# A change to a kernel

A Trainium2 kernel in raw Bass. Each change is traced through the code before it is run; then its result is given, and at the end why.

## The inputs

The reference program's inputs, by name, type and shape:

~~~text
x: float32 [6250, 128]
src: int32 [100000]
dst: int32 [100000]
edge_attr_16: float32 [100000, 16]
edge_type_8: int32 [100000]
edge_weight1: float32 [100000, 1]
L0_gnn_W_l: float32 [128, 128]
L0_gnn_b_l: float32 [128]
L0_gnn_W_r: float32 [128, 128]
L1_gnn_weight: float32 [8, 128, 128]
L1_gnn_bias: float32 [128]
L2_gnn_W: float32 [5, 256, 256]
L2_gnn_w_ih: float32 [768, 256]
L2_gnn_w_hh: float32 [768, 256]
L2_gnn_b_ih: float32 [768]
L2_gnn_b_hh: float32 [768]
L2_gnn_l0_w: float32 [256, 384]
L2_gnn_l0_b: float32 [256]
L2_gnn_l1_w: float32 [128, 256]
L2_gnn_l1_b: float32 [128]
L3_gnn_eW1: float32 [272, 128]
L3_gnn_eb1: float32 [128]
L3_gnn_eW2: float32 [128, 128]
L3_gnn_eb2: float32 [128]
L3_gnn_nW1: float32 [256, 128]
L3_gnn_nb1: float32 [128]
L3_gnn_nW2: float32 [128, 128]
L3_gnn_nb2: float32 [128]
~~~

## The kernel

This version passes the check below. Parts that the changes do not touch are left out, as marked.

~~~python
import math
from contextlib import ExitStack
import concourse.bass as bass
from concourse import mybir
F32 = mybir.dt.float32
I32 = mybir.dt.int32
ALU = mybir.AluOpType
ACT = mybir.ActivationFunctionType
AX = mybir.AxisListType
D = 128
LANES = 125
TILES = 50
NODES = LANES * TILES
# ... lines 14 to 18 left out
SLOT = 128
WIDE = TILES * SLOT
# ... lines 21 to 81 left out
STATE = 2 * D
# ... lines 83 to 94 left out
        self.count, self.unroll, self.before, self.after = count, unroll, before, after
# ... lines 96 to 109 left out
    def wait(self, eng, sem, i, off, per=1):
# ... lines 111 to 131 left out
        state=[dram("state0", (NODES, STATE)), dram("state1", (NODES, STATE))],
# ... lines 133 to 192 left out
    now = [x * y for x, y in zip(signs_of_level(level // 2), signs_of_level(level))]
# ... lines 194 to 222 left out
def sort_edges(nc, K, T, scattered, src, dst, edge_attr, edge_type, edge_weight):
    with ExitStack() as c:
        def sb(name, shape, dt=F32):
            return c.enter_context(nc.sbuf_tensor(name, shape, dt))
        sem = semaphores(nc, c)
        L, C = SLOT, COLS
        FIVE = 5
# ... lines 230 to 255 left out
        before = sb("before", [128, 128])
# ... lines 257 to 259 left out
        first, end, last = sb("first", [128, TILES]), sb("end", [128, TILES]), sb("last", [128, TILES])
# ... lines 261 to 291 left out
        turned = [c.enter_context(nc.psum_tensor(f"turned{q}", [128, 512], F32)) for q in range(2)]
# ... lines 293 to 529 left out
        def _(dve):
# ... lines 531 to 545 left out
            def buckets(k):
# ... lines 547 to 554 left out
                for t in range(SIGNED // FIVE):
                    for n in range(FIVE):
                        col = slice(t * FIVE + n, t * FIVE + n + 1)
# ... lines 558 to 804 left out
    return bass.RuntimeValue.of_register_unchecked(eng.to_reg(value)).with_bounds(min_val=low, max_val=high)
class Turn:
    def __init__(self, eng, rnd, i, rounds=1, visits=CHUNKS):
        self.eng, self.rnd, self.i, self.visits = eng, rnd, i, visits
        self.first = i if isinstance(i, int) else None
# ... lines 810 to 820 left out
    def has(self, b, back=0):
        return self.first is None or 0 <= 2 * self.first + b - LAG - back < TILES
    def place(self, b, back=0):
        return self.two + (b - LAG - back)
    def place_in_round(self, b, back=0):
        return 2 * self.i + (b - LAG - back)
# ... lines 827 to 846 left out
def turns(eng, rnd, body, rounds=1, tail=0, visits=CHUNKS):
# ... lines 848 to 854 left out
def numbers_of(nc, eng, kind, table, at, n, high):
    _, values = nc.values_load_multi_w_load_instructions(
        table[0:1, bass.ds(at, n)], engines=[kind], min_val=0, max_val=high,
        skip_runtime_bounds_check_because="the sort on the chip makes only numbers of the 50 tiles")
    return values
PE, DVE, ACTE, SPE = (mybir.EngineType.PE, mybir.EngineType.DVE, mybir.EngineType.Activation, mybir.EngineType.SP)
def columns_of_places(nc, eng, kind, K, turn, b, table="slot_col1", high=(TILES - 1) * SLOT):
    now, back = turn.has(b), turn.has(b, 1)
# ... lines 863 to 879 left out
def gather_rows(pool, K, S, table, width, word, rnd, gathered=GATHERED):
# ... lines 881 to 891 left out
def relay_rows(nc, sp, K, S, rnd, gathered=GATHERED, visited=CHUNKS):
    halves = -(-gathered // HALF)
    def landed(half):
        q, turn = half % (RING // HALF), RING // HALF
# ... lines 896 to 912 left out
        self.K, self.T, self.loaded, self.done = K, T, loaded, done
# ... lines 914 to 929 left out
def rows_of(nc, pe, K, turn, h, need_at=0):
# ... lines 931 to 938 left out
        last = pe.matmul(slots[k][0:LANES, 0:width], K["onehot"][:, h % ONEHOTS, k, :], rows[:, bass.ds(at[k], width)],
                         start=True, stop=True)
# ... lines 941 to 943 left out
def sum_half(nc, pe, K, S, prod, turn, h, width, scaled=None):
# ... lines 945 to 949 left out
def build_onehots(dve, K, S, q, cols, numbers=None):
# ... lines 951 to 953 left out
def build_first(dve, K, S, numbers=None):
# ... lines 955 to 965 left out
def add_half(nc, dve, K, S, prod, turn, h, added_to, numbers=None):
# ... lines 967 to 969 left out
def phase(nc, name):
    c = ExitStack()
    def sb(n, shape, dt=F32):
        return c.enter_context(nc.sbuf_tensor(f"{name}_{n}", shape, dt))
# ... lines 974 to 976 left out
    def bank(n):
        return c.enter_context(nc.psum_tensor(f"{name}_{n}", [128, 512], F32))
# ... lines 979 to 1002 left out
def layer0(nc, K, T, late, x, w_l, b_l, w_r, rel_weight):
    c, sb, sem, bank = phase(nc, "l0")
    with c:
# ... lines 1006 to 1008 left out
        xs, x1 = sb("xs", [LANES, D]), sb("x1", [LANES, D])
# ... lines 1010 to 1027 left out
        S = GatherSems(sem, "g")
        loaded, ones_set, zeroed = sem("loaded"), sem("ones_set"), sem("zeroed")
# ... lines 1030 to 1041 left out
        agg, state = K["agg"], K["state"]
        ahalves = halves_of(agg)
        FIRST = D // 2 + 1
        def sums(col, n=FIRST):
# ... lines 1046 to 1074 left out
        def _(pe):
# ... lines 1076 to 1092 left out
            def body(turn):
                if turn.first == 2:
                    count_far()
                for b in range(2):
                    now, back = columns_of_places(nc, pe, PE, K, turn, b)
# ... lines 1098 to 1127 left out
        def _(act):
            table = T["rel"].rearrange("(p t r) f -> p t (r f)", p=LANES, r=RELS)
            def body(turn):
                for b in range(2):
                    now, back = columns_of_places(nc, act, ACTE, K, turn, b)
# ... lines 1133 to 1155 left out
                            tile = numbers_of(nc, act, ACTE, K["slot_tile1"], turn.place_in_round(b, 1), 1, TILES - 1)[0]
# ... lines 1157 to 1181 left out
        def _(dve):
            def count_far():
# ... lines 1184 to 1242 left out
                dve.sem_inc(cells_ok, 1)
            def body(turn):
                if turn.first == 2:
                    count_far()
                for b in range(2):
                    now, back = columns_of_places(nc, dve, DVE, K, turn, b)
# ... lines 1249 to 1289 left out
            dve.sem_inc(S.added, CREDIT)
            dve.wait_ge(loaded, 16 * 12)
            turns(dve, 0, body)
class GatedWeights:
    def __init__(self, sb, sem, bank, K, w_ih, w_hh, b_ih, b_hh, l0_w, l1_w):
        self.K, self.biases = K, (b_ih, b_hh)
# ... lines 1296 to 1312 left out
        self.loaded, self.tr_ok, self.tr_used = sem("w_loaded"), sem("w_tr_ok"), sem("w_tr_used")
    def load(self, nc, sp):
        for (name, w, t), r in zip(self.plan, self.raw):
            sp.dma_start(r, w.rearrange("(q p) k -> p q k", p=128)).then_inc(self.loaded, 16)
        with nc.allow_non_contiguous_dma(reason="a few biases by partition"):
            for b, r in zip(self.biases, self.b_raw):
                sp.dma_start(r[:], b.rearrange("(q p) -> p q", p=128)).then_inc(self.loaded, 16)
    def transpose(self, pe):
        pe.wait_ge(self.loaded, 16 * 6)
        for n, (blocks, _) in enumerate(self.jobs):
            if n >= 2:
                pe.wait_ge(self.tr_used, n - 1)
            for j, block in enumerate(blocks):
                last = pe.transpose(self.tr[n % 2][:, j * 128:(j + 1) * 128], block, self.K["ident"][:])
            last.then_inc(self.tr_ok, 1)
# ... lines 1328 to 1331 left out
    def add_biases(self, dve):
        dve.wait_ge(self.loaded, 16 * 6)
# ... lines 1334 to 1336 left out
def layer1(nc, K, T, late, bias, w_ih, w_hh, b_ih, b_hh, l0_w, l1_w):
    c, sb, sem, bank = phase(nc, "l1")
    with c:
# ... lines 1340 to 1346 left out
        S = GatherSems(sem, "g")
        gated = GatedWeights(sb, sem, bank, K, w_ih, w_hh, b_ih, b_hh, l0_w, l1_w)
        loaded, zeros_made, zeroed, scaled = sem("loaded"), sem("zeros_made"), sem("zeroed"), sem("scaled")
# ... lines 1350 to 1352 left out
        agg, state = K["agg"], K["state"]
        def sums(col):
            return agg[0:LANES, bass.ds(col, D)]
        @block.sync
        def _(sp):
            sp.dma_start(bias_all[:], bias.rearrange("(a f) -> a f", a=1).to_broadcast([LANES, D]))\
                .then_inc(loaded, 16)
# ... lines 1360 to 1375 left out
        def _(pe):
            pe.sem_inc(S.summed, CREDIT)
# ... lines 1378 to 1391 left out
        def _(act):
            state_rows = T["state"][0].rearrange("(p t) w -> p t w", p=LANES)
            x2_rows = T["x2"].rearrange("(p t) f -> p t f", p=LANES)
# ... lines 1395 to 1400 left out
            def body(turn):
                for b in range(2):
                    now, _ = columns_of_places(nc, act, ACTE, K, turn, b)
                    for n in range(4):
                        if turn.chunks():
                            scale(turn, 4 * b + n)
                        if n == 1 and now is not None:
                            norm.deviation(act, K, turn.place(b))
                            act.copy(sums(now), K["zeros"][0:LANES, 0:D])
                            act.copy(state[:, bass.ds(now + WIDE, SLOT)], K["zeros"][:, 0:SLOT]).then_inc(cleared, 1)
                        if n == 2 and now is not None:
                            act.wait_ge(tr_ok, turn.place(b) + 1)
                            act.copy(state[:, bass.ds(now, LANES)], tr[:, 0:LANES]).then_inc(kept, 1)
                            odd = (b + 1) % 2
                            tile = numbers_of(nc, act, ACTE, K["slot_tile1"], turn.place_in_round(b), 1, TILES - 1)[0]
                            act.wait_ge(x2_ok, turn.place(b) + 1)
                            act.dma_start(x2_rows[:, bass.ds(tile, 1), :].rearrange("p t f -> p (t f)"), x2[:, odd, :])\
                                .then_inc(stored[odd], 16)
                            act.dma_start(state_rows[:, bass.ds(tile, 1), 0:D].rearrange("p t f -> p (t f)"),
                                          x2[:, odd, :]).then_inc(stored[odd], 16)
# ... lines 1421 to 1423 left out
        def _(dve):
            def body(turn):
                for b in range(2):
                    now, _ = columns_of_places(nc, dve, DVE, K, turn, b)
                    for n in range(4):
                        if turn.chunks():
                            add_half(nc, dve, K, S, prod, turn, 4 * b + n,
                                     lambda col, p: (sums(col), p[0:LANES, 0:D]), numbers)
                        if n == 0 and now is not None:
                            step = Steps(dve, sum_step, turn.place(b) * 2)
                            dve.wait_ge(S.added, turn.chunk(b * GROUP) + CREDIT)
                            step(dve.tensor_tensor(y[:], sums(now), bias_all[:], ALU.add))
                            step(dve.scalar_tensor_tensor(y[:], y[:], 0.0, state[0:LANES, bass.ds(now + WIDE, D)],
                                                          ALU.max, ALU.add))
                            norm.moments(dve, y[:], turn.place(b))
                        if n == 1 and now is not None:
                            odd = (b + 1) % 2
                            if turn.has(b, 2):
                                dve.wait_ge(stored[odd], (turn.pair + (b - 2)) * 32)
                            norm.scaled(dve, x2[:, odd, :], y[:], turn.place(b)).then_inc(x2_ok, 1)
            dve.memset(zero_rows[:], 0.0).then_inc(zeros_made, 1)
            dve.sem_inc(S.added, CREDIT)
# ... lines 1446 to 1448 left out
            dve.wait_ge(loaded, 16)
            turns(dve, 0, body)
            gated.add_biases(dve)
def layer2(nc, K, T, late, w, l0_b, l1_b, e_w1, e_b1, rounds):
    c, sb, sem, bank = phase(nc, "l2")
    with c:
        raw, wt = sb("w_raw", [128, 2, STATE]), sb("w_t", [128, 2, STATE])
        gr, gz, u, ng, dd, new = (sb(n, [128, 2, SLOT]) for n in ("gr", "gz", "u", "ng", "dd", "new"))
# ... lines 1457 to 1459 left out
        xs, xt, hid = sb("xs", [LANES, 2, D]), sb("xt", [D, SLOT]), sb("hid", [D, 2, SLOT])
        y, x3, x3t = sb("y", [LANES, D]), sb("x3", [LANES, 2, D]), sb("x3t", [D, SLOT])
# ... lines 1462 to 1466 left out
        S = GatherSems(sem, "g")
        raw_in, tr_ok, wt_ok, prod_ok, comb_ok = (
            sem(n) for n in ("w_raw_in", "w_tr_ok", "w_t_ok", "w_prod_ok", "w_comb_ok"))
        rh_ps, nz_ps = sem("rh_ps"), sem("nz_ps")
        r_ok, z_ok, u_step, u_ok, n_ok = sem("r_ok"), sem("z_ok"), sem("u_step"), sem("u_ok"), sem("n_ok")
        new_step, new_ok, kept, cleared = sem("new_step"), sem("new_ok"), sem("kept"), sem("cleared")
        rows_ps_ok, row_ok, stored = sem("rows_ps_ok"), sem("row_ok"), [sem("stored0"), sem("stored1")]
        loaded, xs_in = sem("loaded"), [sem("xs_in0"), sem("xs_in1")]
        xt_ps_ok, xt_ok, hid_ps_ok, hid_ok, y_ps_ok, y_step = (
            sem(n) for n in ("xt_ps_ok", "xt_ok", "hid_ps_ok", "hid_ok", "y_ps_ok", "y_step"))
        x3_ok, x3t_ps_ok, x3t_ok, proj_ps_ok, proj_ok = (
            sem(n) for n in ("x3_ok", "x3t_ps_ok", "x3t_ok", "proj_ps_ok", "proj_ok"))
        x3_kept, col_out = sem("x3_kept"), [sem("col_out0"), sem("col_out1")]
# ... lines 1480 to 1482 left out
        state, agg = halves_of(K["state"]), halves_of(K["agg"])
        w_comb, w_hh = K["w_comb"], K["w_hh_t"]
        r_b, h_b, n_b, z_b = (b[:, k * STATE:(k + 1) * STATE].rearrange("p (s n) -> p s n", s=2)
                              for b, k in ((rh, 0), (rh, 1), (nz, 0), (nz, 1)))
        xt_ps, x3t_ps, y_ps = (trs[:, k * SLOT:(k + 1) * SLOT] for k in range(3))
# ... lines 1488 to 1494 stand in the diff
        STORED = 16 * PAIRS
        def nodes(col):
            return bass.ds(col, LANES)
        @block.sync
        def _(sp):
            with nc.allow_non_contiguous_dma(reason="a few biases by partition"):
                sp.dma_start(b0[:], l0_b.rearrange("(q p) -> p q", p=128)).then_inc(loaded, 16)
            sp.dma_start(b1[:], l1_b.rearrange("(a f) -> a f", a=1).to_broadcast([LANES, D])).then_inc(loaded, 16)
            for k in range(2):
                sp.dma_start(w_edge[:, k, :], e_w1[k * D:(k + 1) * D, :]).then_inc(loaded, 16)
            sp.dma_start(b_edge[:], e_b1.rearrange("(a f) -> a f", a=1)).then_inc(loaded, 16)
# ... lines 1506 to 1510 left out
            for rnd in range(LAST):
# ... lines 1512 to 1515 left out
            relay_rows(nc, sp, K, S, LAST, NEAR, NEAR_VISITS)
# ... lines 1517 to 1519 left out
        def _(pool):
            for rnd in range(rounds):
                table = T["state"][rnd % 2]
                if rnd > 0:
                    for q in range(2):
                        pool.wait_ge(stored[q], rnd * STORED + 16)
                gather_rows(pool, K, S, table, STATE, 0, rnd, NEAR)
# ... lines 1527 to 1538 stand in the diff
                pe.wait_ge(S.added, rnd * NEAR_VISITS + CREDIT)
                for s in range(2):
                    for m in range(2):
                        last = pe.transpose(combined[3][:, (m * 2 + s) * 128:(m * 2 + s + 1) * 128],
                                            raw[:, s, m * 128:(m + 1) * 128], K["ident"][:])
                last.then_inc(tr_ok, 1)
                pe.wait_ge(wt_ok, rnd + 1)
                for s in range(2):
                    for h in range(2):
                        for m in range(2):
                            last = pe.matmul(combined[2 * s + h][:, 0:GATES // 2], wt[:, m, s * 128:(s + 1) * 128],
# ... lines 1550 to 1566 left out
            def dense_half(turn, b, part, rnd):
# ... lines 1568 to 1572 left out
                for j in range(STRIP_PART):
                    at = (part * STRIP_PART + j) * LANES
                    for q in range(2):
                        last = pe.matmul(slots[j][0:LANES, :], counts[:, q, at:at + LANES], sources[:, q, :],
# ... lines 1577 to 1597 stand in the diff
                def body(turn):
                    for b in range(2):
                        now, _ = columns_of_places(nc, pe, PE, K, turn, b)
# ... lines 1601 to 1614 stand in the diff
            pe.sem_inc(S.summed, CREDIT)
            pe.wait_ge(need_made, 1)
# ... lines 1617 to 1622 stand in the diff
                    odd = (b + 1) % 2
# ... lines 1624 to 1630 stand in the diff
                                pe.wait_ge(proj_ok, turn.place_in_round(b, 2))
                            for s in range(2):
                                for k in range(3):
                                    v = xt[:, 0:LANES] if k == 2 else new[:, k, 0:LANES]
# ... lines 1635 to 1647 stand in the diff
                            pe.matmul(proj_ps[0:LANES, 0, :], K["ones"][0:1, 0:LANES], b_edge[:],
# ... lines 1649 to 1670 stand in the diff
        @block.scalar
        def _(act):
            def combine(rnd):
                act.wait_ge(tr_ok, rnd + 1)
                act.copy(wt[:].rearrange("p m s -> p (m s)"), combined[3][:]).then_inc(wt_ok, 1)
                act.wait_ge(prod_ok, rnd + 1)
                for s in range(2):
                    for h in range(2):
                        last = act.copy(w_comb[:, s, h * GATES // 2:(h + 1) * GATES // 2],
                                        combined[2 * s + h][:, 0:GATES // 2])
# ... lines 1681 to 1687 stand in the diff
                    act.wait_ge(agg_ps_ok, place + 1)
                    act.copy(agg_t[:, :, 0:LANES], agg_ps[:, :, 0:LANES]).then_inc(agg_t_ok, 1)
                    act.copy(agg[0:LANES, :, bass.ds(col, SLOT)],
                             K["zeros"][0:LANES, None, :].to_broadcast([LANES, 2, SLOT])).then_inc(cleared, 1)
                if n == 1:
                    act.wait_ge(rh_ps, place + 1)
                    act.activation(gr[:, 0, 0:LANES], r_b[:, 0, 0:LANES], ACT.Sigmoid, bias=K["b_rz"][:, 0:1])
                    act.activation(gr[:, 1, 0:LANES], r_b[:, 1, 0:LANES], ACT.Sigmoid, bias=K["b_rz"][:, 1:2])\
                        .then_inc(r_ok, 1)
                if n == 2:
                    act.wait_ge(nz_ps, place + 1)
# ... lines 1699 to 1705 stand in the diff
            strips = T["dense"][0:CELLS].rearrange("(t p w) a -> p t (w a)", p=LANES, w=STRIP_WIDE)
            def load_pair(rnd, pair):
                table = T["state"][rnd % 2].rearrange("(t p) w -> p t w", p=LANES)
                if not isinstance(pair, int) or rnd * DENSE_HALVES + 2 * pair > 0:
                    act.wait_ge(dsummed, 2 * pair + rnd * DENSE_HALVES)
                act.dma_start(sources[:], table[:, bass.ds(2 * pair, 2), :]).then_inc(dloaded, 16)
                act.dma_start(counts, strips[:, bass.ds(2 * pair, 2), :]).then_inc(dloaded, 16)
            def load_next(turn, b, rnd):
                if turn.first == 0 and b == 0 or not turn.parts(b):
# ... lines 1715 to 1721 left out
            x2_rows, col_rows = (T[n].rearrange("(p t) f -> p t f", p=LANES) for n in ("x2", "xcol"))
            for rnd in range(LAST):
                into = T["state"][(rnd + 1) % 2].rearrange("(p t) w -> p t w", p=LANES)
                def body(turn):
                    for b in range(2):
                        now, back = columns_of_places(nc, act, ACTE, K, turn, b)
# ... lines 1728 to 1738 stand in the diff
                                tile = numbers_of(nc, act, ACTE, K["slot_tile1"], turn.place_in_round(b, 1), 1,
                                                  TILES - 1)[0]
# ... lines 1741 to 1748 stand in the diff
            def last_body(turn):
                for b in range(2):
                    now, back = columns_of_places(nc, act, ACTE, K, turn, b)
# ... lines 1752 to 1774 stand in the diff
                            act.wait_ge(proj_ps_ok, place + 1)
                            act.wait_ge(col_out[odd], (turn.i + (b - 3)) * 16 + 16)
                            act.copy(colrow[:, odd, :], proj_ps[0:LANES, 1, :])
                            act.copy(K["agg"][0:LANES, bass.ds(old, D)], proj_ps[0:LANES, 0, :]).then_inc(proj_ok, 1)
# ... lines 1779 to 1796 stand in the diff
        @block.vector
        def _(dve):
            def into(col, p):
                return agg[0:LANES, :, bass.ds(col, D)], p[0:LANES].rearrange("p (s n) -> p s n", s=2)
# ... lines 1801 to 1810 left out
            def dense_half(turn, b, part):
                parity = (turn.parity(4 * b + 3) + 1) % 2 if len(turn.parts(b)) == 1 else part
                cols = numbers_of(nc, dve, DVE, K["slot_col1"], FIRST_STRIP + part * STRIP_PART, STRIP_PART,
# ... lines 1814 to 1817 left out
                for j in range(STRIP_PART):
                    dve.wait_ge(dadded, number * STRIP_PART + (j + CREDIT))
                    sums, of = into(cols[j], slots_of(prod, parity)[j])
                    dve.tensor_tensor(sums, sums, of, ALU.add).then_inc(dadded, 1)
            def gate(turn, n, b, col):
                place = turn.place(b)
                if n == 1:
                    dve.wait_ge(r_ok, place + 1)
                    dve.scalar_tensor_tensor(u[:, 0, 0:LANES], h_b[:, 0, 0:LANES], K["b_n"][:, 1, 0:1],
                                             gr[:, 0, 0:LANES], ALU.add, ALU.mult)
                    dve.scalar_tensor_tensor(u[:, 1, 0:LANES], h_b[:, 1, 0:LANES], K["b_n"][:, 1, 1:2],
# ... lines 1829 to 1835 stand in the diff
                    old = state[:, :, nodes(col)]
                    step = Steps(dve, new_step, place * 2)
                    dve.wait_ge(n_ok, place + 1)
                    step(dve.tensor_tensor(dd[:, :, 0:LANES], old, ng[:, :, 0:LANES], ALU.subtract))
                    step(dve.tensor_tensor(dd[:, :, 0:LANES], dd[:, :, 0:LANES], gz[:, :, 0:LANES], ALU.mult))
                    dve.tensor_tensor(new[:, :, 0:LANES], dd[:, :, 0:LANES], ng[:, :, 0:LANES], ALU.add)\
                        .then_inc(new_ok, 1)
            def body(turn):
                for b in range(2):
                    now, _ = columns_of_places(nc, dve, DVE, K, turn, b)
                    for n in range(4):
                        if turn.chunks(4 * b + n):
                            near_half(turn, b, n, numbers)
                        if now is not None:
                            gate(turn, n, b, now)
# ... lines 1851 to 1858 left out
            dve.wait_ge(masked, 2)
            dve.tensor_single_scalar(code[:, border], code[:, border], own, ALU.subtract).then_inc(masked, 1)
            need = K["visits"][NEED_PART:NEED_PART + 1, :]
            dve.tensor_single_scalar(need[:, NEED_NEAR:NEED_NEAR + NEAR_VISITS // HALF],
# ... lines 1863 to 1868 stand in the diff
            dve.sem_inc(col_out[0], 16)
            dve.sem_inc(col_out[1], 16)
            dve.tensor_copy(numbers[:, 0:SLOT], K["iota_row"][:]).then_inc(numbered, 1)
            dve.wait_ge(numbered, 1)
            build_first(dve, K, S, numbers)
            with dve.Fori(0, LAST) as rnd:
                turns(dve, rnd, body, rounds, visits=NEAR_VISITS)
                dve.wait_ge(cleared, rnd * TILES + TILES)
            def last_body(turn):
                for b in range(2):
                    now, _ = columns_of_places(nc, dve, DVE, K, turn, b)
                    odd = (b + 1) % 2
# ... lines 1881 to 1898 stand in the diff
def edge_mlp(nc, K, T, late, row_in, e_w1, e_w2, e_b2, n_w1, n_b1, n_w2, n_b2, out):
    c, sb, sem, bank = phase(nc, "l3")
    with c:
        HALVES = CHUNKS // HALF
        W = HALF * D
# ... lines 1904 to 1912 left out
        pre1, hid, hid_t = sb("pre1", [128, W]), sb("hid", [128, 2, W]), sb("hid_t", [D, 2, HALF * SLOT])
# ... lines 1914 to 1921 left out
        loaded, zeroed = sem("loaded"), sem("zeroed")
# ... lines 1923 to 1925 left out
        hid_ps_ok, pre1_ok, hid_ok = sem("hid_ps_ok"), sem("pre1_ok"), sem("hid_ok")
# ... lines 1927 to 1929 left out
        hidn_ps_ok, hidn_ok, yn_ps_ok, y_step = sem("hidn_ps_ok"), sem("hidn_ok"), sem("yn_ps_ok"), sem("y_step")
        x4_ok, stored = sem("x4_ok"), [sem("stored0"), sem("stored1")]
        block = c.enter_context(nc.Block())
        source_rows = K["agg"][0:LANES, 0:WIDE]
        x3_rows, x3t = K["agg"][0:LANES, WIDE:2 * WIDE], K["state"][:, WIDE:2 * WIDE]
        sums = K["state"]
        line = Pipeline(HALVES, DEEP, LEAD, 4 * NODE_LAG - 1)
        number, exists, wait_half, run = line.number, line.exists, line.wait, line.run
        def place(i, off, n, back=0):
            k = off // 4 - NODE_LAG - back
            if off % 4 != n or (i is None and not 0 <= k < TILES):
                return None
            return k if i is None else i * (DEEP // 4) + k
        def node_column(eng, kind, k):
            return numbers_of(nc, eng, kind, K["slot_col2"], k, 1, (TILES - 1) * SLOT)[0]
# ... lines 1945 to 1948 left out
        def _(sp):
# ... lines 1950 to 1968 left out
            for k in range(HALF):
                sp.dma_start(w_attr[k * REC2 + 2:(k + 1) * REC2, k * D:(k + 1) * D], e_w1[2 * D:2 * D + ATTR, :])\
                    .then_inc(loaded, 16)
            sp.dma_start(K["chunk_col2"][:], T["chunk_tile2"][0:CHUNKS].rearrange("(a q) -> a q", a=1))\
                .then_inc(loaded, 16)
            sp.dma_start(w2[:], e_w2).then_inc(loaded, 16)
            sp.dma_start(b2[:], e_b2.rearrange("(a f) -> a f", a=1).to_broadcast([128, D])).then_inc(loaded, 16)
            for k in range(2):
                sp.dma_start(w1n[:, k, :], n_w1[k * D:(k + 1) * D, :]).then_inc(loaded, 16)
            sp.dma_start(w2n[:], n_w2).then_inc(loaded, 16)
            sp.dma_start(b1n[:], n_b1.rearrange("(p a) -> p a", a=1)).then_inc(loaded, 16)
            sp.dma_start(b2n[:], n_b2.rearrange("(a f) -> a f", a=1).to_broadcast([LANES, D])).then_inc(loaded, 16)
# ... lines 1981 to 2003 left out
        def _(pe):
            def step(i, off):
# ... lines 2006 to 2025 left out
                if exists(i, off - 1):
                    wait_half(pe, hid_ok, i, off - 1)
# ... lines 2028 to 2049 left out
                if k is not None:
                    col = node_column(pe, PE, k)
# ... lines 2052 to 2055 left out
                    if i is not None or k > 0:
                        pe.wait_ge(hidn_ok, k)
                        pe.wait_ge(y_step, k * 2 - 1)
# ... lines 2059 to 2062 left out
                if k is not None:
                    pe.wait_ge(hidn_ok, k + 1)
                    if i is not None or k > 0:
                        pe.wait_ge(y_step, k * 2 - 1)
                    pe.matmul(yn_ps[0:LANES, 0:D], hidn[:, 0:LANES], w2n[:], start=True, stop=True)\
                        .then_inc(yn_ps_ok, 1)
            pe.wait_ge(loaded, 192)
            run(pe, step)
        @block.scalar
        def _(act):
            def step(i, off):
# ... lines 2074 to 2083 left out
                if exists(i, off):
                    wait_half(act, pre1_ok, i, off)
                    wait_half(act, hid_t_ps_ok, i, off - 2)
                    act.activation(hid[:, off % 2, :], pre1[:], ACT.Silu).then_inc(hid_ok, 1)
# ... lines 2088 to 2102 left out
        def _(dve):
            def step(i, off):
# ... lines 2105 to 2111 left out
                if exists(i, off):
# ... lines 2113 to 2115 left out
                    wait_half(dve, hid_ok, i, off - 1)
# ... lines 2117 to 2141 left out
                if k is not None:
                    col = node_column(dve, DVE, k)
# ... lines 2144 to 2151 left out
            dve.memset(sums[:, 0:WIDE], 0.0).then_inc(zeroed, 1)
            dve.tensor_copy(numbers[:, 0:SLOT], K["iota_row"][:]).then_inc(zeroed, 1)
            dve.wait_ge(zeroed, 3)
            dve.wait_ge(loaded, 192)
            run(dve, step)
def gnn(nc, x, src, dst, edge_attr_16, edge_type_8, edge_weight1, L0_gnn_W_l, L0_gnn_b_l, L0_gnn_W_r,
# ... lines 2158 to 2160 left out
    with ExitStack() as c:
        K = {}
# ... lines 2163 to 2165 left out
        T = tables(nc, c)
# ... lines 2167 to 2170 left out
                ("slot_tile1", [1, TILES], I32), ("slot_col1", [1, TILES], I32),
                ("slot_tile2", [1, TILES], I32), ("slot_col2", [1, TILES], I32),
                ("late_rec", [128, max(LATE_LAYER0, LATE_LAYER1, LATE_ROUND, LATE_LAST), REC_LATE]))
        def sems(name, n):
            return [c.enter_context(nc.semaphore(f"{name}{r}")) for r in range(n)]
# ... lines 2176 to 2218 left out
~~~

## The check

Each version is built for the chip and then run in the instruction-level simulator with its race detector on. The run must end, and the outputs must be finite and agree with the reference within bounds. A version can fail by a data race, a semaphore race, a deadlock, NaN or inf, wrong values, a read of memory that it has not written, or a refusal by the build. The simulator fills memory that was never written with NaN and refuses most reads of bytes that still belong to an earlier tile.

## Change 1, to the kernel above

~~~diff
--- before.py
+++ after.py
@@ -1488,7 +1488,7 @@
         hid_ps, proj_ps = (rest[:, k * STATE:(k + 1) * STATE].rearrange("p (s n) -> p s n", s=2) for k in range(2))
         combined = [rh, nz, trs, prod[0]]
         numbers, numbered = rest, sem("numbered")
-        agg_row, agg_t = dd[0:LANES].rearrange("p s n -> p (s n)"), ng
+        agg_row, agg_t = wt[0:LANES, 0, :], wt[:, 1, :].rearrange("p (s n) -> p s n", s=2)
         taken, agg_ps_ok, agg_t_ok = sem("taken"), sem("agg_ps_ok"), sem("agg_t_ok")
         agg_ps = nz[:, 0:STATE].rearrange("p (s n) -> p s n", s=2)
         LAST = rounds - 1
@@ -1527,12 +1527,14 @@
                 late.scatter(pool, LATE_ROUND if rnd < LAST else LATE_LAST, 2 + rnd)
         @block.tensor
         def _(pe):
-            def product(b, gate, pairs, first=True, end=True):
+            def product(b, gate, pairs, turned=None):
                 for s in range(2):
                     out = slice(gate * STATE + s * D, gate * STATE + (s + 1) * D)
                     for n, (weight, of) in enumerate(pairs):
+                        if n == 2 and s == 0 and turned is not None:
+                            pe.wait_ge(agg_t_ok, turned)
                         last = pe.matmul(b[:, s, 0:LANES], weight[:, n % 2, out], of[n % 2],
-                                         start=first and n == 0, stop=end and n == len(pairs) - 1)
+                                         start=(n == 0), stop=(n == len(pairs) - 1))
                 return last
             def combine(rnd):
                 pe.wait_ge(raw_in, rnd * 16 + 16)
@@ -1577,21 +1579,24 @@
                                          start=(q == 0), stop=(q == 1))
                 last.then_inc(dsummed, 1)
             sums = [agg_t[:, k, 0:LANES] for k in range(2)]
-            def gates(turn, n, b, col, rnd):
+            def gates(turn, n, b, col, between=lambda: None):
                 place = turn.place(b)
                 old = [state[:, k, nodes(col)] for k in range(2)]
                 if n == 0:
+                    pe.wait_ge(u_step, place + 1)
                     product(h_b, 2, [(w_hh, old), (w_hh, old)])
                     pe.wait_ge(taken, place + 1)
+                    pe.wait_ge(u_ok, place + 1)
                     for k in range(2):
                         last = pe.transpose(agg_ps[:, k, 0:LANES], agg_row[:, k * D:(k + 1) * D],
                                             K["ident"][0:LANES, 0:LANES])
                     last.then_inc(agg_ps_ok, 1)
                 if n == 1:
-                    pe.wait_ge(agg_t_ok, place + 1)
-                    product(r_b, 0, [(w_hh, old), (w_hh, old), (w_comb, sums), (w_comb, sums)]).then_inc(rh_ps, 1)
+                    product(r_b, 0, [(w_hh, old), (w_hh, old), (w_comb, sums), (w_comb, sums)], place + 1)\
+                        .then_inc(rh_ps, 1)
                 if n == 2:
                     product(n_b, 2, [(w_comb, sums), (w_comb, sums)])
+                    between()
                     product(z_b, 1, [(w_comb, sums), (w_comb, sums), (w_hh, old), (w_hh, old)]).then_inc(nz_ps, 1)
             def round_of(rnd):
                 combine(rnd)
@@ -1601,14 +1606,14 @@
                         for n in range(4):
                             if turn.chunks(4 * b + n):
                                 near_half(turn, b, n, rnd)
-                            if n == 0 and turn.has(b, 1):
+                            if now is not None:
+                                gates(turn, n, b, now)
+                            if n == 1 and turn.has(b, 1):
                                 pe.wait_ge(new_ok, turn.place(b, 1) + 1)
                                 for s in range(2):
                                     last = pe.transpose(trs[0:LANES, s * D:(s + 1) * D], new[:, s, 0:LANES],
                                                         K["ident"][:])
                                 last.then_inc(rows_ps_ok, 1)
-                            if now is not None:
-                                gates(turn, n, b, now, rnd)
                         for part in turn.parts(b):
                             dense_half(turn, b, part, rnd)
                 turns(pe, rnd, body, rounds, visits=NEAR_VISITS)
@@ -1617,6 +1622,14 @@
             with pe.Fori(0, LAST) as rnd:
                 round_of(rnd)
             combine(LAST)
+            def output(turn, b):
+                pe.wait_ge(hid_ok, turn.place_in_round(b, 1) + 1)
+                if turn.has(b, 2):
+                    pe.wait_ge(x3t_ok, turn.place_in_round(b, 2) + 1)
+                for k in range(2):
+                    last = pe.matmul(y_ps[0:LANES, :], hid[:, k, 0:LANES], K["l1_t"][:, k, :],
+                                     start=(k == 0), stop=(k == 1))
+                last.then_inc(y_ps_ok, 1)
             def last_body(turn):
                 for b in range(2):
                     now, back = columns_of_places(nc, pe, PE, K, turn, b)
@@ -1624,7 +1637,25 @@
                     for n in range(4):
                         if turn.chunks(4 * b + n):
                             near_half(turn, b, n, LAST)
+                        if n == 2 and now is None and back is not None:
+                            output(turn, b)
+                        if now is not None:
+                            gates(turn, n, b, now, between=lambda: output(turn, b) if back is not None else None)
                         if n == 0 and back is not None:
+                            if turn.first == 2:
+                                pe.wait_ge(loaded, 16 * 5)
+                            if turn.has(b, 2):
+                                pe.wait_ge(y_step, turn.place_in_round(b, 2) * 2 + 1)
+                            pe.wait_ge(xs_in[1 - odd], (turn.i - 2) * 16 + 16)
+                            pe.transpose(xt_ps[:, 0:LANES], xs[:, 1 - odd, :], K["ident"][0:LANES, 0:LANES])\
+                                .then_inc(xt_ps_ok, 1)
+                        if n == 0 and turn.has(b, 2):
+                            if back is None:
+                                pe.wait_ge(y_step, turn.place_in_round(b, 2) * 2 + 1)
+                            pe.wait_ge(x3_ok, turn.place_in_round(b, 2) + 1)
+                            pe.transpose(x3t_ps[:, 0:LANES], x3[:, odd, :], K["ident"][0:LANES, 0:LANES])\
+                                .then_inc(x3t_ps_ok, 1)
+                        if n == 1 and back is not None:
                             pe.wait_ge(xt_ok, turn.place_in_round(b, 1) + 1)
                             pe.wait_ge(new_ok, turn.place(b, 1) + 1)
                             if turn.has(b, 3):
@@ -1635,13 +1666,7 @@
                                     last = pe.matmul(hid_ps[:, s, 0:LANES], K["l0_t"][:, k, s * 128:(s + 1) * 128], v,
                                                      start=(k == 0), stop=(k == 2))
                             last.then_inc(hid_ps_ok, 1)
-                        if n == 1 and back is not None:
-                            pe.wait_ge(hid_ok, turn.place_in_round(b, 1) + 1)
-                            for k in range(2):
-                                last = pe.matmul(y_ps[0:LANES, :], hid[:, k, 0:LANES], K["l1_t"][:, k, :],
-                                                 start=(k == 0), stop=(k == 1))
-                            last.then_inc(y_ps_ok, 1)
-                        if n == 1 and turn.has(b, 2):
+                        if n == 3 and turn.has(b, 2):
                             pe.wait_ge(x3t_ok, turn.place_in_round(b, 2) + 1)
                             v = x3t[:, 0:LANES]
                             pe.matmul(proj_ps[0:LANES, 0, :], v, w_edge[:, 0, :], start=True, stop=False)
@@ -1649,22 +1674,6 @@
                                       start=False, stop=True)
                             pe.matmul(proj_ps[0:LANES, 1, :], v, w_edge[:, 1, :], start=True, stop=True)\
                                 .then_inc(proj_ps_ok, 1)
-                        if n == 2 and now is not None:
-                            if turn.first == 1:
-                                pe.wait_ge(loaded, 16 * 5)
-                            if turn.has(b, 1):
-                                pe.wait_ge(y_step, turn.place_in_round(b, 1) * 2 + 1)
-                            pe.wait_ge(xs_in[odd], (turn.i + (b - 2)) * 16 + 16)
-                            pe.transpose(xt_ps[:, 0:LANES], xs[:, odd, :], K["ident"][0:LANES, 0:LANES])\
-                                .then_inc(xt_ps_ok, 1)
-                        if n == 3 and back is not None:
-                            pe.wait_ge(x3_ok, turn.place_in_round(b, 1) + 1)
-                            if now is not None:
-                                pe.wait_ge(xt_ok, turn.place_in_round(b) + 1)
-                            pe.transpose(x3t_ps[:, 0:LANES], x3[:, 1 - odd, :], K["ident"][0:LANES, 0:LANES])\
-                                .then_inc(x3t_ps_ok, 1)
-                        if now is not None:
-                            gates(turn, n, b, now, LAST)
                     for part in turn.parts(b):
                         dense_half(turn, b, part, LAST)
             turns(pe, LAST, last_body, rounds, tail=1, visits=NEAR_VISITS)
@@ -1681,7 +1690,7 @@
                 last.then_inc(comb_ok, 1)
             def take(turn, b, col):
                 act.wait_ge(S.added, turn.chunk(b * GROUP) + CREDIT)
-                act.copy(dd[0:LANES], agg[0:LANES, :, bass.ds(col, SLOT)]).then_inc(taken, 1)
+                act.copy(agg_row.rearrange("p (s n) -> p s n", s=2), agg[0:LANES, :, bass.ds(col, SLOT)]).then_inc(taken, 1)
             def gate(turn, n, b, col):
                 place = turn.place(b)
                 if n == 0:
@@ -1699,7 +1708,7 @@
                     act.activation(gz[:, 0, 0:LANES], z_b[:, 0, 0:LANES], ACT.Sigmoid, bias=K["b_rz"][:, 2:3])
                     act.activation(gz[:, 1, 0:LANES], z_b[:, 1, 0:LANES], ACT.Sigmoid, bias=K["b_rz"][:, 3:4])\
                         .then_inc(z_ok, 1)
-                    act.wait_ge(u_ok, place + 1)
+                    act.wait_ge(u_ok, place + 2)
                     act.activation(ng[:, 0, 0:LANES], u[:, 0, 0:LANES], ACT.Tanh, bias=K["b_n"][:, 0, 0:1])
                     act.activation(ng[:, 1, 0:LANES], u[:, 1, 0:LANES], ACT.Tanh, bias=K["b_n"][:, 0, 1:2])\
                         .then_inc(n_ok, 1)
@@ -1728,11 +1737,12 @@
                         odd = (b + 1) % 2
                         load_next(turn, b, rnd)
                         for n in range(4):
-                            if n == 0 and back is not None:
-                                act.wait_ge(rows_ps_ok, turn.place(b, 1) + 1)
                             if n == 0 and now is not None:
                                 take(turn, b, now)
-                            if n == 0 and back is not None:
+                            if now is not None:
+                                gate(turn, n, b, now)
+                            if n == 1 and back is not None:
+                                act.wait_ge(rows_ps_ok, turn.place(b, 1) + 1)
                                 act.wait_ge(stored[1 - odd], (turn.pair - 2) * 16 + 16)
                                 act.copy(row[:, 1 - odd, :], trs[0:LANES, 0:STATE]).then_inc(row_ok, 1)
                                 act.copy(state[:, :, nodes(back)], new[:, :, 0:LANES]).then_inc(kept, 1)
@@ -1741,8 +1751,6 @@
                                 act.wait_ge(row_ok, turn.place(b, 1) + 1)
                                 act.dma_start(into[:, bass.ds(tile, 1), :].rearrange("p t w -> p (t w)"),
                                               row[:, 1 - odd, :]).then_inc(stored[1 - odd], 16)
-                            if now is not None:
-                                gate(turn, n, b, now)
                 first_pair(rnd)
                 combine(rnd)
                 turns(act, rnd, body, rounds, visits=NEAR_VISITS)
@@ -1752,23 +1760,36 @@
                     odd = (b + 1) % 2
                     load_next(turn, b, LAST)
                     for n in range(4):
+                        if n == 0 and now is not None:
+                            if turn.has(b, 2):
+                                act.wait_ge(y_step, turn.place_in_round(b, 2) * 2 + 2)
+                            tile = numbers_of(nc, act, ACTE, K["slot_tile1"], turn.place_in_round(b), 1, TILES - 1)[0]
+                            act.dma_start(xs[:, odd, :], x2_rows[:, bass.ds(tile, 1), :].rearrange("p t f -> p (t f)"))\
+                                .then_inc(xs_in[odd], 16)
+                            take(turn, b, now)
+                        if now is not None:
+                            gate(turn, n, b, now)
                         if n == 0 and back is not None:
+                            act.wait_ge(xt_ps_ok, turn.place_in_round(b, 1) + 1)
+                            if turn.has(b, 2):
+                                act.wait_ge(x3t_ps_ok, turn.place_in_round(b, 2) + 1)
+                            act.copy(xt[:, 0:LANES], xt_ps[:, 0:LANES]).then_inc(xt_ok, 1)
+                        if n == 0 and turn.has(b, 2):
+                            old = numbers_of(nc, act, ACTE, K["slot_col1"], turn.place_in_round(b, 2), 1,
+                                             (TILES - 1) * SLOT)[0]
+                            act.wait_ge(x3t_ps_ok, turn.place_in_round(b, 2) + 1)
+                            act.copy(x3t[:, 0:LANES], x3t_ps[:, 0:LANES])
+                            act.copy(K["state"][:, bass.ds(old + WIDE, LANES)], x3t_ps[:, 0:LANES]).then_inc(x3t_ok, 1)
+                            act.copy(K["agg"][0:LANES, bass.ds(old + WIDE, D)], x3[:, odd, :]).then_inc(x3_kept, 1)
+                        if n == 1 and back is not None:
                             act.wait_ge(hid_ps_ok, turn.place_in_round(b, 1) + 1)
-                        if n == 0 and now is not None:
-                            take(turn, b, now)
-                        if n == 0 and back is not None:
                             for s in range(2):
                                 last = act.activation(hid[:, s, 0:LANES], hid_ps[:, s, 0:LANES], ACT.Relu,
                                                       bias=b0[:, s:s + 1])
                             last.then_inc(hid_ok, 1)
-                        if n == 2 and now is not None:
-                            act.wait_ge(xt_ps_ok, turn.place_in_round(b) + 1)
-                            act.copy(xt[:, 0:LANES], xt_ps[:, 0:LANES]).then_inc(xt_ok, 1)
-                        if now is not None:
-                            gate(turn, n, b, now)
-                        if n == 1 and back is not None:
+                        if n == 3 and back is not None:
                             norm.deviation(act, K, turn.place_in_round(b, 1))
-                        if n == 1 and turn.has(b, 2):
+                        if n == 3 and turn.has(b, 2):
                             place = turn.place_in_round(b, 2)
                             old = numbers_of(nc, act, ACTE, K["slot_col1"], place, 1, (TILES - 1) * SLOT)[0]
                             tile = numbers_of(nc, act, ACTE, K["slot_tile1"], place, 1, TILES - 1)[0]
@@ -1779,18 +1800,6 @@
                             act.wait_ge(proj_ok, place + 1)
                             act.dma_start(col_rows[:, bass.ds(tile, 1), :].rearrange("p t f -> p (t f)"),
                                           colrow[:, odd, :]).then_inc(col_out[odd], 16)
-                        if n == 1 and turn.has(b, -1):
-                            if turn.has(b, 1):
-                                act.wait_ge(y_step, turn.place_in_round(b, 1) * 2 + 2)
-                            tile = numbers_of(nc, act, ACTE, K["slot_tile1"], turn.place_in_round(b, -1), 1,
-                                              TILES - 1)[0]
-                            act.dma_start(xs[:, 1 - odd, :], x2_rows[:, bass.ds(tile, 1), :].rearrange("p t f -> p (t f)"))\
-                                .then_inc(xs_in[1 - odd], 16)
-                        if n == 3 and back is not None:
-                            act.wait_ge(x3t_ps_ok, turn.place_in_round(b, 1) + 1)
-                            act.copy(x3t[:, 0:LANES], x3t_ps[:, 0:LANES])
-                            act.copy(K["state"][:, bass.ds(back + WIDE, LANES)], x3t_ps[:, 0:LANES]).then_inc(x3t_ok, 1)
-                            act.copy(K["agg"][0:LANES, bass.ds(back + WIDE, D)], x3[:, 1 - odd, :]).then_inc(x3_kept, 1)
             first_pair(LAST)
             combine(LAST)
             turns(act, LAST, last_body, rounds, tail=1, visits=NEAR_VISITS)
@@ -1829,7 +1838,7 @@
                                              gr[:, 1, 0:LANES], ALU.add, ALU.mult).then_inc(u_step, 1)
                 if n == 2:
                     dve.wait_ge(z_ok, place + 1)
-                    dve.wait_ge(u_step, place + 1)
+                    dve.wait_ge(u_step, place + 2)
                     dve.tensor_tensor(u[:, :, 0:LANES], u[:, :, 0:LANES], n_b[:, :, 0:LANES], ALU.add)\
                         .then_inc(u_ok, 1)
                 if n == 3:
@@ -1863,6 +1872,8 @@
                                      need[:, 0:NEAR_VISITS // HALF], float(NEAR_HALVES), ALU.min).then_inc(need_made, 1)
             dve.wait_ge(masked, 3)
             dve.sem_inc(dadded, CREDIT)
+            dve.sem_inc(u_step, 1)
+            dve.sem_inc(u_ok, 1)
             dve.sem_inc(S.added, CREDIT)
             dve.sem_inc(stored[0], 16)
             dve.sem_inc(stored[1], 16)
@@ -1881,18 +1892,18 @@
                     for n in range(4):
                         if turn.chunks(4 * b + n):
                             near_half(turn, b, n, following=False)
-                        if n == 1 and turn.has(b, 1):
+                        if n == 2 and turn.has(b, 1):
                             step = Steps(dve, y_step, turn.place_in_round(b, 1) * 2)
                             dve.wait_ge(y_ps_ok, turn.place_in_round(b, 1) + 1)
                             step(dve.tensor_tensor(y[:], y_ps[0:LANES, :], b1[:], ALU.add))
                             step(dve.scalar_tensor_tensor(y[:], y[:], 0.0, xs[:, 1 - odd, :], ALU.max, ALU.add))
                             norm.moments(dve, y[:], turn.place_in_round(b, 1))
-                        if n == 2 and turn.has(b, 1):
+                        if now is not None:
+                            gate(turn, n, b, now)
+                        if n == 3 and turn.has(b, 1):
                             if turn.has(b, 3):
                                 dve.wait_ge(x3_kept, turn.place_in_round(b, 2))
                             norm.scaled(dve, x3[:, 1 - odd, :], y[:], turn.place_in_round(b, 1)).then_inc(x3_ok, 1)
-                        if now is not None:
-                            gate(turn, n, b, now)
                     for part in turn.parts(b):
                         dense_half(turn, b, part)
             turns(dve, LAST, last_body, rounds, visits=NEAR_VISITS)
~~~

### Trace

1. Hunks in order.
 - `agg_row`, `agg_t` move from `dd`/`ng` into `wt`.
 - `product` gains a wait on `agg_t_ok` inside the r group.
 - PE `gates` gains `u_step` and `u_ok` waits and a `between` call.
 - The round body moves the row transposes in `trs` from n=0 to n=1.
 - PE `last_body` gets `output`, and xt, x3t, hid, y and proj move between quarters and turns.
 - ACT `take` writes `wt`; its `u_ok` wait becomes `place + 2`; the row copy moves to n=1; `last_body` is reordered, with `xs` loads at n=0.
 - DVE waits `u_step` at `place + 2`, adds 1 to `u_step` and `u_ok` at the start, and moves y to n=2 and scaled to n=3.

2. `wt` is `[128, 2, STATE]` with STATE 256. `wt[0:LANES, 0, :]` is [125, 256] and `wt[:, 1, :]` viewed as (2, 128) is [128, 2, 128], so the shapes fit. Does a round's use collide with `combine`? PE reads `wt` in the products; ACT waits `prod_ok` before its weight copies, then reaches `take`. The line signalling `prod_ok` is left out. At the next round ACT rewrites `wt` only after `tr_ok`, which PE signals after every earlier matmul; the Trainium skill's TensorE page says matmuls start and complete in program order. Within a round, ACT rewrites `agg_row` at place p having waited `agg_ps_ok` for p-1, and `agg_t` having waited `nz_ps` for p-1. The reuse is covered.

3. Are the credited counters right? After the initial 1, `u_step` is p+2 once place p finishes. At place 0, PE needs 1, the credit; ACT and DVE need 2, the real increment. At place 20, PE needs 21, which place 19 supplies, and DVE needs 22. At place 49 these are 50 and 51. `place` carries on through the rounds. The credits stand before the Fori on DVE, so no wait for a real increment can be met by the credit alone.

4. Banks rh and nz. `h_b` and `r_b` share rh. The PE wait on `u_step` covers DVE's reads of `h_b`, and these followed `r_ok`, so ACT's reads of `r_b` are also over. `agg_ps` overlays `n_b` in nz; `u_ok` at place+1 covers DVE's read of `n_b` for p-1, and that followed `z_ok`, so ACT's read of `z_b` is over. `n_b` is rewritten at n=2, after `agg_t_ok` was waited for inside `product`, so ACT has left `agg_ps`. The wait inside r's open group admits no other start into rh. `between()` runs after the n group ended and before z starts, and writes trs.

5. Round body: may PE's row transposes at turn p overwrite trs while ACT copies the row of p-2? ACT made that copy at n=1 of turn p-1, before its n=2 gate gives `n_ok`; DVE's `new_ok` for p-1 depends on that, and PE waits `new_ok`. This holds at drain turn 50 too, where no gate runs. Next, DVE overwrites `new` at p after `n_ok` p; ACT has by then waited `rows_ps_ok` and copied `new` to `state` at n=1. `gz` and `ng` are rewritten after `nz_ps` p, which follows PE's wait on `new_ok` p-1.

6. `last_body` indices. The kernel's `odd` and `first` tests place now at 2i+b-3. For back = 2i+b-4, its slot load number is i-2 for both b: i=2, b=0 gives place 0, wait 16; i=2, b=1 gives place 1, wait 16; i=14, b=0 gives place 24, the thirteenth load in slot 0, wait 208. `(turn.i - 2) * 16 + 16` gives these; the last back, 49 at i=26, b=1, gives 400, the 25th load. `turn.first == 2` is exactly where back begins, so `loaded` (80) is waited for before the first xt.

7. Bank trs holds xt, x3t and y. At turn p:
 - xt for p-1 waits `y_step` at 2(p-2)+1, DVE's read of y for p-2. ACT's earlier reads were closed by `xt_ok` at n=1 and `x3t_ok` at n=2 of turn p-1.
 - x3t for p-2 follows; ACT's xt copy waits for both `xt_ps_ok` and `x3t_ps_ok`, so it cannot read the bank while x3t is written.
 - y waits `x3t_ok` for p-2, and `xt_ok` was waited for at n=1.
 - Turn 51 has no back; the explicit `if back is None` wait covers y of 49. Turn 50 reaches `output` through `now is None and back is not None`.

8. Bank rest holds hid and proj. hid at turn p waits `proj_ok` at p-2, meaning projections through p-3, the latest issued. proj at n=3 follows PE's `hid_ok` wait at n=2. At turn 51 it finds hid read already at turn 50.

9. SBUF reuse. `xs` for p waits `y_step` 2(p-2)+2, the residual read of that slot; the xt transpose was earlier. `x3` at back p-1 waits `x3_kept` of p-2, covering p-3, which shares its slot. `x3t`, `xt` and `hid` are overwritten only after a PE signal issued behind their readers. `new`, read by hid at n=1, is guarded by ACT's `hid_ps_ok` wait before `n_ok`. ACT's `old` column is that of p-2, whose gates and clear are past.

10. Can the reordered waits form a cycle? At turn p: PE xt, x3t; ACT xt, x3t; PE r, hid; ACT r gate, hid; PE n, y, z; DVE y and ACT z; DVE u; ACT tanh; DVE moments, then ACT deviation at n=3, then DVE scaled. PE at turn p+1 waits `u_ok` p and `x3_ok` p-1, both from turn p. ACT's `xs` wait at p+1 needs `y_step` of p-1, from turn p, n=2. Every edge goes forward. Turns 50 and 51 keep this with tail 1 on PE and ACT; DVE ends its work on 49 at turn 50, n=3.

11. No new illegal operand appears: PSUM is touched by PE, ACT and DVE only, and the Trainium skill's PSUM page permits that where accesses to a bank are ordered. The riskiest access is `agg_ps` written over `n_b` at n=0; the new `pe.wait_ge(u_ok, place + 1)` closes it. No fault was found, so a pass is the forecast; residual doubt lies in the hidden helpers.

Verdict before the run: it passes the check (chance of passing: 84 in 100).

### Result

The version passed the check. It also gave the right result on a Trainium2 chip.

## Why change 1 passed

A near version failed with a data race:

~~~text
PsumBankConflict: PSUM bank conflict (core 0): Activation READ(l2_trs) and the earlier PE WRITE(l2_trs) both use PSUM bank 6, partitions 0-31, and nothing orders them: the earlier instruction is PE instruction #12468 and engine Activation is only synchronized with PE instructions through #12467.
Prior Instruction I-53262 :  PE Matmult wait:S[l2_x3_ok]>=1 out=[dt.float32@l2_trs_set+128:[[512, 128], [1, 125]]] in=[dt.float32@ident_set:[[128, 125], [1, 125]], dt.float32@l2_x3_set:[[256, 125], [1, 128]]] start_tensor_calc=True stop_tensor_calc=True is_transpose=True tile_size=(128, 128) tile_position=(0, 0)  update:S[l2_x3t_ps_ok]++1
[cut]
~~~

From that version to this one:

~~~diff
--- before.py
+++ after.py
@@ -1772,4 +1772,6 @@
                         if n == 0 and back is not None:
                             act.wait_ge(xt_ps_ok, turn.place_in_round(b, 1) + 1)
+                            if turn.has(b, 2):
+                                act.wait_ge(x3t_ps_ok, turn.place_in_round(b, 2) + 1)
                             act.copy(xt[:, 0:LANES], xt_ps[:, 0:LANES]).then_inc(xt_ok, 1)
                         if n == 0 and turn.has(b, 2):
~~~

The tightest place is the bank behind `trs`, which holds `xt_ps`, `x3t_ps` and `y_ps` side by side. In `last_body`, PE issues the transpose into `xt_ps` and, when `turn.has(b, 2)`, the one into `x3t_ps` right after it, with no wait on ACT's read between them. Columns differ, but the Trainium skill's PSUM page makes the unit bank and quadrant: a TensorE write beside a ScalarE read there collides even at disjoint columns.

The line that holds it is `act.wait_ge(x3t_ps_ok, turn.place_in_round(b, 2) + 1)`, under `if turn.has(b, 2):` ahead of ACT's copy of `xt_ps`. ACT then reads only after both PE writes, and PE's next write, `y_ps`, waits `xt_ok` and `x3t_ok`.

The near version lacks those two lines. Its message names the pair's PE side: instruction #12468, a transpose into `l2_trs_set+128`, waiting `l2_x3_ok` at 1 and updating `l2_x3t_ps_ok`. That is the first `x3t_ps` write. ACT, synchronized only through #12467, reads `l2_trs`; the cut message does not print that instruction, but it is likely the copy of `xt_ps`. The near version on a chip: not run.

The trace in hindsight. The forecast was right. Step 7 decided it: it found that ACT's xt copy waits for both `xt_ps_ok` and `x3t_ps_ok`, "so it cannot read the bank while x3t is written", and the near version's message shows that this wait is needed. Step 10 has one item out of order: on DVE `norm.moments` is issued at n=2 ahead of the gate that writes `u`, so it does not come after DVE u and ACT tanh; the edges still go forward, and its conclusion stands. Recounted, step 6's waits of 16, 208 and 400 and step 3's 21, 22, 50 and 51 agree with the code. Step 2 relied on the left-out `prod_ok` line and said so. Step 6 used a lag of 3 whose definition is not printed, and steps 7 and 9 use the numbering of `Steps`, also left out; step 10's order of moments, deviation and scaled rests on left-out `norm` code. The pass on simulator and chip settles the doubt about those helpers for this run.

To carry over. When a reordering puts two PE writes to different columns of one PSUM bank back to back, check that the other engine's read of the first result also waits for the second write, since the bank and quadrant decide the conflict.
